# A change to a kernel

A Trainium2 kernel in raw Bass. Each change is traced through the code before it is run; then its result is given, and at the end why.

## The inputs

From the reference program:

~~~python
kernel_name = 'mk_decoder_preln_d2_seqx_r4_52ee72'
~~~

The reference program's inputs, by name, type and shape:

~~~text
x: float32 [2, 512, 512]
ctx_2048: float32 [2, 1024, 512]
L0_attn_Wq: float32 [512, 512]
L0_attn_Wk: float32 [512, 512]
L0_attn_Wv: float32 [512, 512]
L0_attn_Wo: float32 [512, 512]
L0_xattn_wq: float32 [512, 512]
L0_xattn_bq: float32 [512]
L0_xattn_wkv: float32 [1024, 512]
L0_xattn_bkv: float32 [1024]
L0_xattn_wp: float32 [512, 512]
L0_xattn_bp: float32 [512]
L0_ffn_wg: float32 [8, 512]
L0_ffn_w1: float32 [8, 512, 704]
L0_ffn_w2: float32 [8, 352, 512]
L1_attn_w_project: float32 [1536, 512]
L1_attn_w_out: float32 [512, 512]
L1_xattn_q_w: float32 [512, 2048]
L1_xattn_q_b: float32 [2048]
L1_xattn_k_w: float32 [512, 2048]
L1_xattn_k_b: float32 [2048]
L1_xattn_v_w: float32 [512, 2048]
L1_xattn_v_b: float32 [2048]
L1_xattn_ki_w: float32 [512, 2048]
L1_xattn_ki_b: float32 [2048]
L1_xattn_vi_w: float32 [512, 2048]
L1_xattn_vi_b: float32 [2048]
L1_xattn_o_w: float32 [2048, 512]
L1_xattn_o_b: float32 [512]
L1_xattn_nq_s: float32 [2048]
L1_xattn_nkt_s: float32 [2048]
L1_xattn_nki_s: float32 [2048]
L1_ffn_sw1: float32 [2, 512, 352]
L1_ffn_sb1: float32 [2, 352]
L1_ffn_sw2: float32 [2, 352, 512]
L1_ffn_sb2: float32 [2, 512]
L1_ffn_rw1: float32 [32, 512, 352]
L1_ffn_rb1: float32 [32, 352]
L1_ffn_rw2: float32 [32, 352, 512]
L1_ffn_rb2: float32 [32, 512]
L1_ffn_router_w: float32 [512, 32]
L1_ffn_router_b: float32 [32]
~~~

## The kernel

This version passes the check below. Parts that the changes do not touch are left out, as marked.

~~~python
from contextlib import ExitStack
import numpy as np
import concourse.bass as bass
from concourse import mybir
P = 128
B, S, D = 2, 512, 512
T = B * S
NT = T // P
KC = D // P
H = 16
DH = D // H
HPC = P // DH
CTX = 1024
NE0, NE1, NSH = 8, 32, 2
TOP0, TOP1 = 2, 6
F = 352
FCH = [(0, 128), (128, 128), (256, 96)]
DX = 128
INNER = H * DX
# ... lines 20 to 24 left out
ROUND = 12582912.0
# ... lines 26 to 31 left out
X_AXIS = mybir.AxisListType.X
class Stage:
    def __init__(self, nc, name):
        self.nc, self.name, self.stack, self.sems = nc, name, ExitStack(), []
    def sbuf(self, name, shape, dt=F32):
        return self.stack.enter_context(self.nc.sbuf_tensor(f"{self.name}_{name}", shape, dt))
    def sem(self, name):
        s = self.nc.alloc_semaphore(f"{self.name}_{name}")
        self.sems.append(s)
        return s
# ... lines 42 to 50 left out
def load_constants(nc, g, x, ident, ones):
    with Stage(nc, "init") as st:
        loaded = st.sem("loaded")
        cast = st.sem("cast")
        with nc.Block() as block:
            @block.sync
            def _(sp):
                sp.dma_start(g.x[:, :, :], x.rearrange("(t p) d -> p t d", p=P)).then_inc(loaded, 16)
                sp.dma_start(g.ident[:, :], ident).then_inc(loaded, 16)
                sp.dma_start(g.ones[:, :], ones).then_inc(loaded, 16)
            @block.vector
            def _(dve):
                dve.wait_ge(loaded, 48)
                nc.vector.tensor_copy(g.ident16[:, :], g.ident[:, :]).then_inc(cast, 1)
                nc.vector.memset(g.ln_eps[:, :], LN_EPS).then_inc(cast, 1)
                nc.vector.memset(g.rms_eps[:, :], RMS_EPS).then_inc(cast, 1)
                dve.wait_ge(cast, 3)
def layer_norm(nc, g, name, turn=True, rows_dram=None, prefetch=None):
    with Stage(nc, name) as st:
        stats = st.sbuf("stats", [P, NT, 6])
        mv = st.sbuf("mv", [P, NT, 2])
        std = st.sbuf("std", [P, NT])
        rstd = st.sbuf("rstd", [P, NT])
        xn = st.sbuf("xn", [P, NT, D]) if turn else g.xt[:, :, :].rearrange("p k (a d) -> p (k a) d", d=D)
        stats_done, mean_done, std_done = st.sem("stats_done"), st.sem("mean_done"), st.sem("std_done")
# ... lines 76 to 88 stand in the diff
                        sp.dma_start(rows_dram[a * P:b * P, :].rearrange("(t p) d -> p t d", p=P),
                                     xn[:, a:b, :]).then_inc(rows_stored, 16)
                    sp.wait_ge(rows_stored, 32)
            @block.vector
            def _(dve):
                for t in range(NT):
# ... lines 95 to 105 left out
            def _(act):
                act.wait_ge(mean_done, NT)
                nc.scalar.activation(std[:, :], mv[:, :, 1], ACT.Sqrt, bias=g.ln_eps[:, 0:1]).then_inc(std_done, 1)
                for t in range(NT if turn else 0):
                    act.wait_ge(turned, t + 1)
                    nc.scalar.activation(g.xt[:, :, t * P:(t + 1) * P],
                                         g.ps[:, t % 4, :].rearrange("p (k c) -> p k c", k=KC),
                                         ACT.Copy).then_inc(copied, 1)
# ... lines 114 to 123 left out
def self_attention(nc, g, name, wqkv, wo, rope, mask):
    with Stage(nc, name) as st:
# ... lines 126 to 144 left out
        with Stage(nc, name + "_out") as ou:
            made, added = ou.sem("made"), ou.sem("added")
# ... lines 147 to 159 left out
                def _(dve):
                    for t in range(NT):
                        dve.wait_ge(made, t + 1)
                        nc.vector.tensor_tensor(g.x[:, t, :], g.x[:, t, :], g.ps[:, t % 4, :],
                                                ALU.add).then_inc(added, 1)
# ... lines 165 to 168 left out
    def __init__(self, st, qk):
        self.qk = qk
        self.parts = [st.sbuf(f"parts{n}", [P, 4, S], F32R) for n in range(2)]
        self.packed = [st.sbuf(f"packed{n}", [self.ROWS, HPC, 2, S], F32R) for n in range(2)]
        self.high_done, self.low_done = st.sem("high_done"), st.sem("low_done")
        self.packed_in = [st.sem(f"packed_in{n}") for n in range(2)]
# ... lines 175 to 189 left out
def project_self(nc, g, st, w, w_loaded, rope, qk, v, wos, wo, wo_loaded, masks, mask, heads):
    made, copied = st.sem("made"), st.sem("copied")
    v_made, v_copied = st.sem("v_made"), st.sem("v_copied")
    units = [(c, b, qk[:, part, :, :], part) for part in range(2) for c in range(KC) for b in range(B)]
    RAW = 3
    if rope:
        cos, sin, swap = st.sbuf("cos", [P, S]), st.sbuf("sin", [P, S]), st.sbuf("swap", [P, P])
        raw, rc, rs = st.sbuf("raw", [P, RAW, S]), st.sbuf("rc", [P, 2, S]), st.sbuf("rs", [P, 2, S])
# ... lines 198 to 265 left out
            def _(pool):
                pool.wait_ge(r_loaded, 48)
                for j in range(len(units)):
                    pool.wait_ge(copied, j + 1)
                    if j >= 2:
                        pool.wait_ge(rotated, j - 1)
                    nc.gpsimd.tensor_tensor(rc[:, j % 2, :], raw[:, j % RAW, :], cos[:, :],
                                            ALU.mult).then_inc(cos_done, 1)
# ... lines 274 to 287 left out
def self_core(nc, g, st, heads, v, ot, masks, spare):
    NI, QB, U = B * KC, S // P, 2 * (S // P)
    N = NI * U
    SKEW, LAG, PR = 3, 2, 6
# ... lines 292 to 309 left out
        def _(sp):
            for i in range(2, NI):
                sp.wait_ge(scores, U * (i - 1))
                heads.pack(sp, i)
# ... lines 314 to 432 left out
        def _(pool):
            for u in range(N):
                i, qb, p, n = place(u)
                s = u % PR
                pool.wait_ge(rinv_done, u + 1)
                nc.gpsimd.tensor_tensor(prob[:, 2 * s:2 * s + 2, 0:n], prob[:, 2 * s:2 * s + 2, 0:n],
                                        rinv[:, s, :, 0:1].to_broadcast([P, 2, n]), ALU.mult).then_inc(prob_done, 1)
def cross_core(nc, g, st, packs, v, ot):
# ... lines 441 to 444 left out
    SHARES = ((0, 0, 0, 4, 4, 4, 4, 0), (3, 2, 2, 2, 3, 2, 2, 0))
# ... lines 446 to 537 left out
        def _(pool):
            for n in range(1, SLOTS):
                packs.put_ones(nc, n)
# ... lines 541 to 575 left out
        self.rows = st.sbuf("rows", [self.PIECES, 2, 2, P], F32R)
# ... lines 577 to 579 left out
        self.row_turned, self.row_high, self.row_low = st.sem("row_turned"), st.sem("row_high"), st.sem("row_low")
# ... lines 581 to 669 left out
    top = st.sbuf("top", [P, NT + 2 * KC])
    scale = st.sbuf("scale", [P, NT + 2 * KC])
# ... lines 672 to 678 left out
    raw, low = st.sbuf("raw", [P, HELD, S]), st.sbuf("low", [P, HELD, S], F32R)
# ... lines 680 to 685 left out
    tops, scaled, inverted, shifted, clipped = (st.sem("tops"), st.sem("scaled"), st.sem("inverted"),
                                                st.sem("shifted"), st.sem("clipped"))
    ints = st.sem("ints")
    turned, turned_done = st.sem("turned"), st.sem("turned_done")
    diag_done, row_made, row_done = st.sem("diag_done"), st.sem("row_made"), st.sem("row_done")
# ... lines 691 to 931 left out
def output_cross0(nc, g, st, ot, wpt, wp_scale, bp):
# ... lines 933 to 935 left out
    top, scale, inv = st.sbuf("top", [P, NT]), st.sbuf("scale", [P, NT]), st.sbuf("inv", [P, NT])
# ... lines 937 to 939 left out
    b_loaded, diag_done, row_made, row_done = st.sem("b_loaded"), st.sem("diag_done"), st.sem("row_made"), st.sem("row_done")
    rows, tops, scaled, inverted = st.sem("rows"), st.sem("tops"), st.sem("scaled"), st.sem("inverted")
    shifted, clipped, ints = st.sem("shifted"), st.sem("clipped"), st.sem("ints")
    turned, turned_done, made, y_done, added = (st.sem("turned"), st.sem("turned_done"), st.sem("made"),
                                                st.sem("y_done"), st.sem("added"))
    biased = st.sem("biased")
    with nc.Block() as block:
        @block.sync
        def _(sp):
            sp.dma_start(bps[:, :], bp.partition_broadcast(P)).then_inc(b_loaded, 16)
        @block.gpsimd
        def _(pool):
            pool.wait_ge(b_loaded, 16)
            for t in range(NT):
                nc.gpsimd.tensor_tensor(g.x[:, t, :], g.x[:, t, :], bps[:, :], ALU.add).then_inc(biased, 1)
# ... lines 955 to 988 left out
        def _(dve):
# ... lines 990 to 1007 left out
            for t in range(NT):
# ... lines 1009 to 1015 left out
                nc.vector.tensor_tensor(g.x[:, t, :], g.x[:, t, :], y[:, t % 2, :], ALU.add).then_inc(added, 1)
        def put(act, t):
            act.wait_ge(turned, t + 1)
            nc.scalar.activation(oqt[:, t, :, :],
                                 g.ps[:, t % 2, 0:256].bitcast(BF16).rearrange("p (k c) -> p k c", k=KC),
                                 ACT.Copy).then_inc(turned_done, 1)
        @block.scalar
        def _(act):
            act.wait_ge(row_made, 1)
            nc.scalar.activation(ws_row[:, :], g.ps[:, 7, :], ACT.Copy).then_inc(row_done, 1)
            for t in range(NT):
                act.wait_ge(clipped, t + 1)
                nc.scalar.activation(o_int[:, t, :], rounded[:, t, :], ACT.Copy, bias=-ROUND).then_inc(ints, 1)
# ... lines 1029 to 1084 stand in the diff
            then(nc.vector.tensor_tensor(logit[:, :, :], logit[:, :, :], over(inv[:, :]), ALU.mult))
            for t in range(NT):
# ... lines 1087 to 1105 stand in the diff
    b1, b2 = st.sbuf("b1", [P, NF]), st.sbuf("b2", [1, D])
    ht = st.sbuf("ht", [P, NF, T])
    w1_loaded, w2_loaded = st.sem("w1_loaded"), st.sem("w2_loaded")
    h_made = st.sem("h_made")
    h_done = st.sem("h_done")
    y_made = st.sem("y_made")
    y_added = st.sem("y_added")
    picks_added = st.sem("picks_added")
    stored = st.sem("stored")
    with nc.Block() as block:
        @block.sync
        def _(sp):
            sp.dma_start(w1[:, :, :], a["L1_ffn_sw1"][e].rearrange("(k p) f -> p k f", p=P)).then_inc(w1_loaded, 16)
            sp.dma_start(b1[:, :], a["sb1_cols"][e]).then_inc(w1_loaded, 16)
# ... lines 1120 to 1130 left out
            def _(pool):
                pool_work(pool, picks_added)
        @block.tensor
        def _(pe):
            pe.wait_ge(w1_loaded, 32)
            for u in range(HU):
                half, f = divmod(u, NF)
                f0, fn = FCH[f]
# ... lines 1139 to 1145 left out
            for t in range(NT):
# ... lines 1147 to 1154 left out
                mm.then_inc(y_made, 1)
        @block.scalar
        def _(act):
            act.wait_ge(w1_loaded, 32)
            for u in range(HU):
                half, f = divmod(u, NF)
                f0, fn = FCH[f]
                act.wait_ge(h_made, u + 1)
                nc.scalar.activation(ht[0:fn, f, half * 512:(half + 1) * 512], g.ps[0:fn, u % 4, :], ACT.Relu,
                                     bias=b1[0:fn, f:f + 1]).then_inc(h_done, 1)
        @block.vector
        def _(dve):
            def add(t):
                dve.wait_ge(y_made, t + 1)
                if add_picks is not None:
# ... lines 1170 to 1175 stand in the diff
            else:
                for t in range(HALF):
                    add_picks(dve, t, picks_added)
                for t in range(HALF):
                    add(t)
                    add_picks(dve, HALF + t, picks_added)
                for t in range(HALF, NT):
                    add(t)
# ... lines 1184 to 1291 stand in the diff
    R = 4
    NR = blocks // R
    w1s = [st.sbuf(f"w1_{n}", [P, KC, W1]) for n in range(R)]
    w2s = [st.sbuf(f"w2_{n}", [P, NF, D]) for n in range(R)]
    b1s = st.sbuf("b1s", [P, R, NF])
# ... lines 1297 to 1299 left out
    ht = st.sbuf("ht", [P, 2, NF, P])
# ... lines 1301 to 1310 left out
    h_made = st.sem("h_made")
    silu_done = st.sem("silu_done")
    h_done = st.sem("h_done")
    y_made = st.sem("y_made")
# ... lines 1315 to 1324 left out
    with nc.Block() as block:
# ... lines 1326 to 1339 left out
        def _(pool):
            def put(i, s):
# ... lines 1342 to 1470 left out
def combine(nc, g, st, top_k, places, best, y_dram, last=None):
    RING = 8
    rows = st.sbuf("rows", [P, RING, D])
    loaded = [st.sem(f"loaded{n}") for n in range(RING)]
    def gather(pool, added):
# ... lines 1476 to 1482 left out
    def add_picks(dve, t, added):
        for k in range(top_k):
            n = t * top_k + k
            dve.wait_ge(loaded[n % RING], 16 * (n // RING + 1))
            if k:
                dve.wait_ge(added, n)
            nc.vector.scalar_tensor_tensor(g.x[:, t, :], rows[:, n % RING, :], best[:, t, k:k + 1], g.x[:, t, :],
                                           ALU.mult, ALU.add).then_inc(added, 1)
# ... lines 1491 to 1493 left out
    added = st.sem("added")
    with nc.Block() as block:
        @block.gpsimd
        def _(pool):
            gather(pool, added)
        @block.vector
# ... lines 1500 to 1593 stand in the diff
    q_dram = nc.dram_tensor("q_raw", (B * H, P, S), F32, kind="Internal").ap()
    v_dram = nc.dram_tensor("v_rows", (B * H, NKT, P, DX), F32, kind="Internal").ap()
    with Stage(nc, name) as st:
        rk = st.sbuf("rk", [P, B * CTX])
        rq = st.sbuf("rq", [P, T])
        k_scale = st.sbuf("k_scale", [P, 2, B * H])
        with Stage(nc, name + "_made") as md:
# ... lines 1601 to 1614 left out
def output_cross1(nc, g, st, ot, wo, bo, o_loaded):
    RING = 2
# ... lines 1617 to 1619 left out
    head_made, made, added, biased = st.sem("head_made"), st.sem("made"), st.sem("added"), st.sem("biased")
    with nc.Block() as block:
        @block.gpsimd
        def _(pool):
            pool.wait_ge(o_loaded, 32)
            for t in range(NT):
                nc.gpsimd.tensor_tensor(g.x[:, t, :], g.x[:, t, :], bo[:, :], ALU.add).then_inc(biased, 1)
# ... lines 1627 to 1641 left out
        def _(act):
            act.wait_ge(o_loaded, 32)
            for h in range(H):
                if h >= RING:
                    act.wait_ge(head_made, h - RING + 1)
                nc.scalar.activation(o_high[:, h % RING, :, :], ot[:, h:B * H:H, :], ACT.Copy).then_inc(o_highs, 1)
                nc.scalar.activation(w_high[:, h % RING, :], wo[:, h, :], ACT.Copy).then_inc(w_highs, 1)
# ... lines 1649 to 1665 left out
def project_kq1(nc, g, st, a, ctx_high, ctx_low, k_dram, q_dram, rk, rq, k_scale):
    UH = 6
    EVEN = NIMG // 2 * 2
    NEXT = 3
    NS = B * CTX + T
# ... lines 1671 to 1675 left out
    cols = st.sbuf("cols", [P, 3, H])
    bias = st.sbuf("bias", [P, 2, 3])
    bias_put = st.sem("bias_put")
    norm_cols = st.sbuf("norm_cols", [P, 3, H])
    raw = st.sbuf("raw", [P, UH, 512])
    sums = g.xt[:, 0:NS // T, :].rearrange("p k n -> p (k n)")
# ... lines 1682 to 1690 left out
    b_loaded, made, done = st.sem("b_loaded"), st.sem("made"), st.sem("done")
    squared, summed, zeroed = st.sem("squared"), st.sem("summed"), st.sem("zeroed")
    stored = [st.sem(f"stored{n}") for n in range(UH)]
    total, rooted, inverted, scaled = st.sem("total"), st.sem("rooted"), st.sem("inverted"), st.sem("scaled")
# ... lines 1695 to 1709 left out
            def load(h):
                sp.wait_ge(w_lows, h)
                load_weights(sp, h)
# ... lines 1713 to 1886 left out
def project_v1(nc, g, st, a, ctx_high, ctx_low, v_dram):
# ... lines 1888 to 1890 left out
    EDGE, REST = divmod(NIMG, P)
    assert REST == 1
    RING = 4
# ... lines 1894 to 1896 left out
    rows = g.xt[:, 0:2, :].rearrange("p k (a n) -> p (k a) n", n=512)
    bias = g.xt[:, 2:4, :].rearrange("p k (a n) -> p k a n", n=512)
    loaded = [st.sem(f"loaded{m}") for m in range(2)]
    w_highs, w_lows = st.sem("w_highs"), st.sem("w_lows")
    made, done, edged = st.sem("made"), st.sem("done"), st.sem("edged")
# ... lines 1902 to 1956 left out
        def _(act):
            for n in range(NG):
                if n >= 2:
                    act.wait_ge(made, UT * (n - 1))
                for m in range(2):
                    act.wait_ge(loaded[m], 32 * (n + 1))
                    nc.scalar.activation(w_high[n % 2][:, m, :, :], w[:, m, :, :], ACT.Copy).then_inc(w_highs, 1)
# ... lines 1964 to 1968 left out
        def _(pool):
            pool.wait_ge(w_lows, 2)
            for n in range(1, NG):
                for m in range(2):
                    split_low(pool, nc.gpsimd, n, m)
# ... lines 1974 to 2021 left out
    turned = [st.sem(f"turned{n}") for n in range(2)]
# ... lines 2023 to 2202 left out
            def _(sp):
                sp.dma_start(out.rearrange("(t p) d -> p t d", p=P), g.x[:, :, :]).then_inc(stored, 16)
                sp.wait_ge(stored, 16)
# ... lines 2206 to 2208 left out
        def sb(name, shape, dt=F32):
            return stack.enter_context(nc.sbuf_tensor(name, shape, dt))
        g.x = sb("residual", [P, NT, D])
        g.xt = sb("normed", [P, KC, T])
        g.ident, g.ident16, g.ones = sb("identity", [P, P]), sb("identity16", [P, P], BF16), sb("all_ones", [P, P])
        g.ln_eps, g.rms_eps = sb("ln_eps", [P, 1]), sb("rms_eps", [P, 1])
        g.ps = stack.enter_context(nc.psum_tensor("ps", [P, 8, 512], F32))
# ... lines 2216 to 2260 left out
    sb1 = np.asarray(inputs["L1_ffn_sb1"])
# ... lines 2262 to 2290 left out
~~~

## The check

Each version is built for the chip and then run in the instruction-level simulator with its race detector on. The run must end, and the outputs must be finite and agree with the reference within bounds. A version can fail by a data race, a semaphore race, a deadlock, NaN or inf, wrong values, a read of memory that it has not written, or a refusal by the build. The simulator fills memory that was never written with NaN and refuses most reads of bytes that still belong to an earlier tile. The race detector takes semaphore waits and drains, with what follows from them, as order. Queue order serves between TensorE's matmuls and transposes, except in the row-tile case below; on another engine it does not order a compute instruction's write after an earlier compute instruction's read, whatever the distance. It also counts as data races, when nothing orders them, two engines on one PSUM bank and 32-partition quadrant, reads included; two matmuls from different row tiles of one tiling mode into one bank and quadrant; and two Pool instructions in which different Q7 cores both read or both write the same 16 partitions, the cores being counted from each operand's start partition. A wait on an engine's compute instruction covers its earlier compute instructions. Most reads of SBUF or PSUM bytes last written under another tensor's name are refused, padding included.

## Change 1, to the kernel above

~~~diff
--- before.py
+++ after.py
@@ -76,13 +76,14 @@
         rstd_done, normed, turned, copied = st.sem("rstd_done"), st.sem("normed"), st.sem("turned"), st.sem("copied")
         rows_stored = st.sem("rows_stored")
         with nc.Block() as block:
-            if prefetch is not None:
+            if prefetch is not None and rows_dram is None:
                 @block.sync
                 def _(sp):
                     prefetch(sp)
             if rows_dram is not None:
                 @block.sync
                 def _(sp):
+                    prefetch(sp)
                     for half in range(2):
                         a, b = half * NT // 2, (half + 1) * NT // 2
                         sp.wait_ge(normed, b)
@@ -1029,56 +1030,191 @@
                 if t >= 1:
                     put(act, t - 1)
             put(act, NT - 1)
-def router(nc, g, st, wr, bias, experts, top_k, gates, iota_e, pick, best):
-    w = st.sbuf("w", [P, KC, experts])
-    bs = st.sbuf("bs", [P, experts])
-    logit = st.sbuf("logit", [P, NT, experts])
-    top = st.sbuf("top", [P, NT])
+class RouteLoads:
+    def __init__(self, st, a, experts, wr, bias, shared, b2_rows):
+        self.a, self.wr, self.bias, self.shared, self.b2_rows, self.experts = a, wr, bias, shared, b2_rows, experts
+        self.w = st.sbuf("w", [P, KC, experts])
+        self.bs = st.sbuf("bs", [P, experts]) if bias is not None else None
+        self.iota, self.ids = st.sbuf("iota", [P, P]), st.sbuf("ids", [P, NT])
+        self.earlier = st.sbuf("earlier", [P, P])
+        self.loaded, self.tables_loaded = st.sem("route_loaded"), st.sem("tables_loaded")
+        if shared:
+            self.w1, self.w2 = st.sbuf("sw1", [P, KC, F]), st.sbuf("sw2", [P, len(FCH), D])
+            self.b1, self.b2 = st.sbuf("sb1", [P, len(FCH)]), st.sbuf("b2", [experts + 1, D])
+            self.w1_loaded, self.w2_loaded = st.sem("w1_loaded"), st.sem("w2_loaded")
+    def load(self, sp):
+        a = self.a
+        sp.dma_start(self.w[:, :, :], self.wr.rearrange("(k p) e -> p k e", p=P)).then_inc(self.loaded, 16)
+        if self.bias is not None:
+            sp.dma_start(self.bs[:, :], self.bias.partition_broadcast(P)).then_inc(self.loaded, 16)
+        sp.dma_start(self.iota[:, :], a["iota"].partition_broadcast(P)).then_inc(self.tables_loaded, 16)
+        sp.dma_start(self.ids[:, :], a["ids"]).then_inc(self.tables_loaded, 16)
+        sp.dma_start(self.earlier[:, :], a["earlier"]).then_inc(self.tables_loaded, 16)
+    def load_shared(self, sp, e):
+        a = self.a
+        sp.dma_start(self.w1[:, :, :], a["L1_ffn_sw1"][e].rearrange("(k p) f -> p k f", p=P)).then_inc(self.w1_loaded, 16)
+        sp.dma_start(self.b1[:, :], a["sb1_cols"][e]).then_inc(self.w1_loaded, 16)
+        sp.dma_start(self.b2[0:self.experts, :], self.b2_rows).then_inc(self.w2_loaded, 16)
+        sp.dma_start(self.b2[self.experts:self.experts + 1, :], a["L1_ffn_sb2"][e:e + 1, :]).then_inc(self.w2_loaded, 16)
+        sp.dma_start(self.w2[:, 0:2, :], a["L1_ffn_sw2"][e, 0:256, :].rearrange("(c p) n -> p c n", p=P)
+                     ).then_inc(self.w2_loaded, 16)
+        sp.dma_start(self.w2[0:FCH[2][1], 2, :], a["L1_ffn_sw2"][e, 256:F, :]).then_inc(self.w2_loaded, 16)
+def route(nc, g, st, r, experts, top_k, best, places, block_row, index, blocks):
+    E, NF, HALF = experts, len(FCH), NT // 2
+    shape = [P, NT, E]
+    logit, top = st.sbuf("logit", shape), st.sbuf("top", [P, NT])
     total, inv = st.sbuf("total", [P, NT]), st.sbuf("inv", [P, NT])
     at, atf = st.sbuf("at", [P, NT, 8], U32), st.sbuf("atf", [P, NT, 8])
     ksum, kinv = st.sbuf("ksum", [P, NT]), st.sbuf("kinv", [P, NT])
-    part = st.sbuf("part", [P, NT, experts])
-    iota = st.sbuf("iota", [P, experts])
-    loaded, made, exped, step = st.sem("loaded"), st.sem("made"), st.sem("exped"), st.sem("step")
-    shape = [P, NT, experts]
-    def over(a):
-        return a.rearrange("p (t o) -> p t o", o=1).to_broadcast(shape)
-    with nc.Block() as block:
-        @block.sync
-        def _(sp):
-            sp.dma_start(w[:, :, :], wr.rearrange("(k p) e -> p k e", p=P)).then_inc(loaded, 16)
-            sp.dma_start(iota[:, :], iota_e[0:experts].partition_broadcast(P)).then_inc(loaded, 16)
-            if bias is not None:
-                sp.dma_start(bs[:, :], bias.partition_broadcast(P)).then_inc(loaded, 16)
-        @block.tensor
+    pick, mine = st.sbuf("pick", [P, top_k, NT, E]), st.sbuf("mine", shape, BF16)
+    earlier16, ones16 = st.sbuf("earlier16", [P, P], BF16), st.sbuf("ones16", [P, P], BF16)
+    limits, above = st.sbuf("limits", [P, NT]), st.sbuf("above", [P, E, NT])
+    counts, need = st.sbuf("counts", [P, E]), st.sbuf("need", [P, E])
+    ends = [st.sbuf(f"ends{n}", [P, E]) for n in range(2)]
+    begin, base = st.sbuf("begin", [P, E]), st.sbuf("base", shape)
+    spread = st.sbuf("spread", [P, top_k, NT * E])
+    place, scaled = st.sbuf("place", [P, top_k * NT]), st.sbuf("scaled", [P, top_k * NT])
+    block, at_row = st.sbuf("block", [P, top_k * NT]), st.sbuf("at_row", [P, top_k * NT])
+    spots, owner = st.sbuf("spots", [P, 2, NT, P], F32R), st.sbuf("owner", [P, 2, NT, blocks])
+    tokens = st.sbuf("tokens", [P, 2, NT, blocks], F32R)
+    past, row = st.sbuf("past", [blocks, E]), st.sbuf("row", [blocks, 1])
+    made, exped, step = st.sem("made"), st.sem("exped"), st.sem("step")
+    tables, picked, counted, ranked = st.sem("tables"), st.sem("picked"), st.sem("counted"), st.sem("ranked")
+    spots_done, tokens_done, indexed = st.sem("spots_done"), st.sem("tokens_done"), st.sem("indexed")
+    row_done, row_turned, put = st.sem("row_done"), st.sem("row_turned"), st.sem("put")
+    if r.shared:
+        gates, part = st.sbuf("gates", shape), st.sbuf("part", shape)
+        gt, ht = st.sbuf("gt", [E + 1, T]), st.sbuf("ht", [P, NF, T])
+        share = st.sbuf("share", [P, 1])
+        gated, ones_put, gates_turned, gt_done = st.sem("gated"), st.sem("ones_put"), st.sem("gates_turned"), st.sem("gt_done")
+        h_made, h_done, y_made, y_added = st.sem("h_made"), st.sem("h_done"), st.sem("y_made"), st.sem("y_added")
+    def over(x):
+        return x.rearrange("p (t o) -> p t o", o=1).to_broadcast(shape)
+    def along(x, n):
+        return x.rearrange("p (t o) -> p t o", o=1).to_broadcast([P, NT, n])
+    def across(x, n):
+        return x.rearrange("p (o n) -> p o n", o=1).to_broadcast([P, NT, n])
+    with nc.Block() as blk:
+        if r.shared:
+            @blk.sync
+            def _(sp):
+                r.load_shared(sp, 0)
+        @blk.tensor
         def _(pe):
-            pe.wait_ge(loaded, 32 if bias is None else 48)
+            def hidden(u):
+                half, f = divmod(u, NF)
+                f0, fn = FCH[f]
+                if u >= 4:
+                    pe.wait_ge(h_done, u - 3)
+                for k in range(KC):
+                    mm = nc.tensor.matmul(g.ps[0:fn, 4 + u % 4, :], r.w1[:, k, f0:f0 + fn],
+                                          g.xt[:, k, half * 512:(half + 1) * 512], start=(k == 0), stop=(k == KC - 1))
+                mm.then_inc(h_made, 1)
+            def outputs(t):
+                if t >= 4:
+                    pe.wait_ge(y_added, t - 3)
+                nc.tensor.matmul(g.ps[:, 4 + t % 4, :], gt[:, t * P:(t + 1) * P], r.b2[:, :], start=True, stop=False)
+                for f, (f0, fn) in enumerate(FCH):
+                    mm = nc.tensor.matmul(g.ps[:, 4 + t % 4, :], ht[0:fn, f, t * P:(t + 1) * P], r.w2[0:fn, f, :],
+                                          start=False, stop=(f == NF - 1))
+                mm.then_inc(y_made, 1)
+            pe.wait_ge(r.loaded, 16 if r.bias is None else 32)
             for t in range(NT):
                 for k in range(KC):
-                    mm = nc.tensor.matmul(g.ps[:, 0, t * experts:(t + 1) * experts], g.xt[:, k, t * P:(t + 1) * P],
-                                          w[:, k, :], start=(k == 0), stop=(k == KC - 1))
+                    mm = nc.tensor.matmul(g.ps[:, 0, t * E:(t + 1) * E], g.xt[:, k, t * P:(t + 1) * P], r.w[:, k, :],
+                                          start=(k == 0), stop=(k == KC - 1))
             mm.then_inc(made, 1)
-        @block.scalar
+            if r.shared:
+                pe.wait_ge(r.w1_loaded, 32)
+                for u in range(2 * NF):
+                    hidden(u)
+            pe.wait_ge(tables, 2)
+            pe.wait_ge(counted, 1)
+            for t in range(NT):
+                for j in range(t + 1):
+                    nc.tensor.matmul(g.ps[:, 1, t * E:(t + 1) * E], earlier16[:, :] if j == t else ones16[:, :],
+                                     mine[:, j, :], start=(j == 0), stop=(j == t))
+            for j in range(NT):
+                mm = nc.tensor.matmul(g.ps[:, 2, 0:E], ones16[:, :], mine[:, j, :], start=(j == 0), stop=(j == NT - 1))
+            mm.then_inc(ranked, 1)
+            if r.shared:
+                pe.wait_ge(gated, 2 * top_k - 1)
+                for t in range(NT):
+                    mm = nc.tensor.transpose(g.ps[0:E, 3 * (t // HALF), t % HALF * P:(t % HALF + 1) * P], gates[:, t, :],
+                                             g.ident[:, :])
+                mm.then_inc(gates_turned, 1)
+                pe.wait_ge(r.w2_loaded, 64)
+                pe.wait_ge(h_done, 2 * NF)
+                pe.wait_ge(ones_put, 1)
+                pe.wait_ge(gt_done, 2)
+                for t in range(HALF):
+                    outputs(t)
+            for k in range(top_k):
+                pe.wait_ge(spots_done, k + 1)
+                pe.wait_ge(tokens_done, k + 1)
+                for t in range(NT):
+                    mm = nc.tensor.matmul(g.ps[:, 0, 0:blocks], spots[:, k % 2, t, :], tokens[:, k % 2, t, :],
+                                          start=(k == 0 and t == 0), stop=(k == top_k - 1 and t == NT - 1))
+                mm.then_inc(indexed, 1)
+            pe.wait_ge(row_done, 1)
+            nc.tensor.transpose(g.ps[0:1, 2, 0:blocks], row[:, :], g.ident[0:blocks, 0:blocks]).then_inc(row_turned, 1)
+            if r.shared:
+                for t in range(HALF, NT):
+                    outputs(t)
+        @blk.scalar
         def _(act):
             act.wait_ge(step, 3)
             nc.scalar.activation(logit[:, :, :], logit[:, :, :], ACT.Exp).then_inc(exped, 1)
-        @block.vector
+            if r.shared:
+                act.wait_ge(r.w1_loaded, 32)
+                for u in range(2 * NF):
+                    half, f = divmod(u, NF)
+                    f0, fn = FCH[f]
+                    act.wait_ge(h_made, u + 1)
+                    nc.scalar.activation(ht[0:fn, f, half * 512:(half + 1) * 512], g.ps[0:fn, 4 + u % 4, :], ACT.Relu,
+                                         bias=r.b1[0:fn, f:f + 1]).then_inc(h_done, 1)
+                act.wait_ge(gates_turned, 1)
+                for half in range(2):
+                    nc.scalar.activation(gt[0:E, half * 512:(half + 1) * 512], g.ps[0:E, 3 * half, :], ACT.Copy,
+                                         scale=float(NSH)).then_inc(gt_done, 1)
+        if r.shared:
+            @blk.gpsimd
+            def _(pool):
+                nc.gpsimd.memset(gt[E:E + 1, :], 1.0).then_inc(ones_put, 1)
+                pool.wait_ge(ones_put, 1)
+                pool.wait_ge(picked, 1)
+                for k in range(top_k):
+                    if k:
+                        pool.wait_ge(gated, 2 * k - 1)
+                    ins = nc.gpsimd.tensor_tensor(gates[:, :, :] if k == 0 else part[:, :, :], pick[:, k],
+                                                  best[:, :, k:k + 1].to_broadcast(shape), ALU.mult)
+                    ins.then_inc(gated, 1)
+                    if k:
+                        pool.wait_ge(gated, 2 * k)
+                        nc.gpsimd.tensor_tensor(gates[:, :, :], gates[:, :, :], part[:, :, :], ALU.add).then_inc(gated, 1)
+        @blk.vector
         def _(dve):
             done = [0]
             def then(ins):
                 ins.then_inc(step, 1)
                 done[0] += 1
                 dve.wait_ge(step, done[0])
-            raw = g.ps[:, 0, 0:NT * experts].rearrange("p (t e) -> p t e", t=NT)
             dve.wait_ge(made, 1)
-            if bias is None:
+            raw = g.ps[:, 0, 0:NT * E].rearrange("p (t e) -> p t e", t=NT)
+            if r.bias is None:
                 then(nc.vector.tensor_copy(logit[:, :, :], raw))
             else:
-                dve.wait_ge(loaded, 48)
+                dve.wait_ge(r.loaded, 32)
                 then(nc.vector.tensor_tensor(logit[:, :, :], raw,
-                                             bs[:, :].rearrange("p (o e) -> p o e", o=1).to_broadcast(shape), ALU.add))
+                                             r.bs[:, :].rearrange("p (o e) -> p o e", o=1).to_broadcast(shape), ALU.add))
             then(nc.vector.tensor_reduce(top[:, :], logit[:, :, :], X_AXIS, ALU.max))
             then(nc.vector.tensor_tensor(logit[:, :, :], logit[:, :, :], over(top[:, :]), ALU.subtract))
+            dve.wait_ge(r.tables_loaded, 48)
+            nc.vector.tensor_copy(earlier16[:, :], r.earlier[:, :]).then_inc(tables, 1)
+            nc.vector.memset(ones16[:, :], 1.0).then_inc(tables, 1)
+            if r.shared:
+                nc.vector.memset(share[:, :], 1.0 / NSH).then_inc(tables, 1)
+            then(nc.vector.tensor_scalar(limits[:, :], r.iota[:, 0:NT], float(P), None, ALU.mult))
             dve.wait_ge(exped, 1)
             then(nc.vector.tensor_reduce(total[:, :], logit[:, :, :], X_AXIS, ALU.add))
             then(nc.vector.reciprocal(inv[:, :], total[:, :]))
@@ -1087,19 +1223,73 @@
                 then(nc.vector.max(best[:, t, :], logit[:, t, :]))
                 then(nc.vector.max_index(at[:, t, :], best[:, t, :], logit[:, t, :]))
             then(nc.vector.tensor_copy(atf[:, :, :], at[:, :, :]))
+            for k in range(top_k):
+                then(nc.vector.tensor_tensor(pick[:, k],
+                                             r.iota[:, 0:E].rearrange("p (o e) -> p o e", o=1).to_broadcast(shape),
+                                             atf[:, :, k:k + 1].to_broadcast(shape), ALU.is_equal))
+            with nc.allow_low_precision(reason="sums of zeros and a single one are exact"):
+                nc.vector.tensor_reduce(mine[:, :, :], pick[:, :, :, :].rearrange("p k t e -> p t e k"), X_AXIS,
+                                        ALU.add).then_inc(counted, 1)
             then(nc.vector.tensor_reduce(ksum[:, :], best[:, :, 0:top_k], X_AXIS, ALU.add))
             then(nc.vector.tensor_scalar(ksum[:, :], ksum[:, :], TOPK_EPS, None, ALU.add))
             then(nc.vector.reciprocal(kinv[:, :], ksum[:, :]))
             then(nc.vector.tensor_tensor(best[:, :, :], best[:, :, :],
                                          kinv[:, :].rearrange("p (t o) -> p t o", o=1).to_broadcast([P, NT, 8]), ALU.mult))
+            nc.vector.tensor_copy(kinv[:, :], ksum[:, :]).then_inc(picked, 1)
+            dve.wait_ge(ranked, 1)
+            then(nc.vector.tensor_copy(counts[:, :], g.ps[:, 2, 0:E]))
+            then(nc.vector.tensor_tensor(above[:, :, :],
+                                         counts[:, :].rearrange("p (e o) -> p e o", o=1).to_broadcast([P, E, NT]),
+                                         limits[:, :].rearrange("p (o n) -> p o n", o=1).to_broadcast([P, E, NT]),
+                                         ALU.is_gt))
+            then(nc.vector.tensor_reduce(need[:, :], above[:, :, :], X_AXIS, ALU.add))
+            then(nc.vector.tensor_copy(ends[0][:, :], need[:, :]))
+            w, n = 1, 0
+            while w < E:
+                then(nc.vector.tensor_copy(ends[1 - n][:, 0:w], ends[n][:, 0:w]))
+                then(nc.vector.tensor_tensor(ends[1 - n][:, w:E], ends[n][:, w:E], ends[n][:, 0:E - w], ALU.add))
+                w, n = 2 * w, 1 - n
+            end = ends[n]
+            then(nc.vector.tensor_tensor(begin[:, :], end[:, :], need[:, :], ALU.subtract))
+            then(nc.vector.tensor_scalar(begin[:, :], begin[:, :], float(P), None, ALU.mult))
+            then(nc.vector.tensor_tensor(base[:, :, :], g.ps[:, 1, 0:NT * E].rearrange("p (t e) -> p t e", t=NT),
+                                         begin[:, :].rearrange("p (o e) -> p o e", o=1).to_broadcast(shape), ALU.add))
+            then(nc.vector.tensor_tensor(spread[:, :, :], pick[:, :, :, :].rearrange("p k t e -> p k (t e)"),
+                                         base[:, :, :].rearrange("p (o t) e -> p o (t e)", o=1).to_broadcast(
+                                             [P, top_k, NT * E]), ALU.mult))
+            then(nc.vector.tensor_reduce(place[:, :], spread[:, :, :].rearrange("p k (t e) -> p (k t) e", t=NT), X_AXIS,
+                                         ALU.add))
+            then(nc.vector.tensor_scalar(scaled[:, :], place[:, :], 1.0 / P, -0.5 * (P - 1) / P, ALU.mult, ALU.add))
+            then(nc.vector.tensor_scalar(scaled[:, :], scaled[:, :], ROUND, None, ALU.add))
+            then(nc.vector.tensor_scalar(block[:, :], scaled[:, :], -ROUND, None, ALU.add))
+            then(nc.vector.scalar_tensor_tensor(at_row[:, :], block[:, :], -float(P), place[:, :], ALU.mult, ALU.add))
             for k in range(top_k):
-                then(nc.vector.tensor_tensor(pick[:, k], iota[:, :].rearrange("p (o e) -> p o e", o=1).to_broadcast(shape),
-                                             atf[:, :, k:k + 1].to_broadcast(shape), ALU.is_equal))
-                then(nc.vector.tensor_tensor(gates if k == 0 else part[:, :, :], pick[:, k],
-                                             best[:, :, k:k + 1].to_broadcast(shape), ALU.mult))
-                if k:
-                    then(nc.vector.tensor_tensor(gates, gates, part[:, :, :], ALU.add))
-def shared_expert(nc, g, st, a, e, share, pool_work=None, top_k=0, add_picks=None, out=None):
+                if k >= 2:
+                    dve.wait_ge(indexed, k - 1)
+                cols = slice(k * NT, (k + 1) * NT)
+                then(nc.vector.tensor_tensor(owner[:, k % 2, :, :], across(r.iota[:, 0:blocks], blocks),
+                                             along(block[:, cols], blocks), ALU.is_equal))
+                nc.vector.tensor_tensor(tokens[:, k % 2, :, :], owner[:, k % 2, :, :], along(r.ids[:, :], blocks),
+                                        ALU.mult).then_inc(tokens_done, 1)
+                nc.vector.tensor_tensor(spots[:, k % 2, :, :], across(r.iota[:, :], P), along(at_row[:, cols], P),
+                                        ALU.is_equal).then_inc(spots_done, 1)
+            then(nc.vector.tensor_tensor(past[:, :], r.ids[0:blocks, 0:1].to_broadcast([blocks, E]), end[0:blocks, :],
+                                         ALU.is_ge))
+            then(nc.vector.tensor_reduce(row[:, :], past[:, :], X_AXIS, ALU.add))
+            nc.vector.tensor_scalar(row[:, :], row[:, :], float(E - 1), None, ALU.min).then_inc(row_done, 1)
+            nc.vector.tensor_copy(places[:, :], place[:, :]).then_inc(put, 1)
+            dve.wait_ge(indexed, top_k)
+            nc.vector.tensor_copy(index[:, :], g.ps[:, 0, 0:blocks]).then_inc(put, 1)
+            dve.wait_ge(row_turned, 1)
+            nc.vector.tensor_copy(block_row[:, :], g.ps[0:1, 2, 0:blocks]).then_inc(put, 1)
+            if r.shared:
+                dve.wait_ge(tables, 3)
+                for t in range(NT):
+                    dve.wait_ge(y_made, t + 1)
+                    nc.vector.scalar_tensor_tensor(g.x[:, t, :], g.ps[:, 4 + t % 4, :], share[:, 0:1], g.x[:, t, :],
+                                                   ALU.mult, ALU.add).then_inc(y_added, 1)
+            dve.wait_ge(put, 3)
+def shared_expert(nc, g, st, a, e, share, share_set, pool_work=None, top_k=0, add_picks=None, out=None):
     NF, HALF = len(FCH), NT // 2
     HU = 2 * NF
     w1, w2 = st.sbuf("w1", [P, KC, F]), st.sbuf("w2", [P, NF, D])
@@ -1170,6 +1360,8 @@
                     dve.wait_ge(picks_added, top_k * (t + 1))
                 nc.vector.scalar_tensor_tensor(g.x[:, t, :], g.ps[:, 4 + t % 4, :], share[:, 0:1], g.x[:, t, :],
                                                ALU.mult, ALU.add).then_inc(y_added, 1)
+            nc.vector.memset(share[:, :], 1.0 / NSH).then_inc(share_set, 1)
+            dve.wait_ge(share_set, 1)
             if add_picks is None:
                 for t in range(NT):
                     add(t)
@@ -1184,108 +1376,6 @@
 def blocks_bound(experts, top_k):
     most = (T * top_k + experts * (P - 1)) // P
     return -(-most // 4) * 4
-def place_tokens(nc, g, st, a, experts, top_k, pick, places, block_row, blocks, zeros_stored, table):
-    mine = st.sbuf("mine", [P, NT, experts])
-    earlier = st.sbuf("earlier", [P, P])
-    iota = st.sbuf("iota", [P, P])
-    limits = st.sbuf("limits", [P, NT])
-    above = st.sbuf("above", [P, experts, NT])
-    counts = st.sbuf("counts", [P, experts])
-    need = st.sbuf("need", [P, experts])
-    ends = [st.sbuf(f"ends{n}", [P, experts]) for n in range(2)]
-    begin = st.sbuf("begin", [P, experts])
-    base = st.sbuf("base", [P, NT, experts])
-    spread = st.sbuf("spread", [P, top_k, NT * experts])
-    place = st.sbuf("place", [P, top_k * NT])
-    past = st.sbuf("past", [1, blocks, experts])
-    row = st.sbuf("row", [1, blocks])
-    zeros = st.sbuf("zeros", [P, blocks])
-    loaded, step, ranked, zeroed = st.sem("loaded"), st.sem("step"), st.sem("ranked"), st.sem("zeroed")
-    with nc.Block() as block:
-        @block.sync
-        def _(sp):
-            sp.dma_start(earlier[:, :], a["earlier"]).then_inc(loaded, 16)
-            sp.dma_start(iota[:, :], a["iota"].partition_broadcast(P)).then_inc(loaded, 16)
-            sp.wait_ge(zeroed, 1)
-            sp.dma_start(table.rearrange("(p n) o -> p (n o)", p=P), zeros[:, :]).then_inc(zeros_stored, 16)
-        @block.gpsimd
-        def _(pool):
-            nc.gpsimd.memset(zeros[:, :], 0.0).then_inc(zeroed, 1)
-        @block.tensor
-        def _(pe):
-            pe.wait_ge(loaded, 32)
-            pe.wait_ge(step, 1)
-            for t in range(NT):
-                for j in range(t + 1):
-                    nc.tensor.matmul(g.ps[:, 1, t * experts:(t + 1) * experts],
-                                     earlier[:, :] if j == t else g.ones[:, :], mine[:, j, :], start=(j == 0),
-                                     stop=(j == t))
-            for j in range(NT):
-                mm = nc.tensor.matmul(g.ps[:, 2, 0:experts], g.ones[:, :], mine[:, j, :], start=(j == 0),
-                                      stop=(j == NT - 1))
-            mm.then_inc(ranked, 1)
-        @block.vector
-        def _(dve):
-            done = [0]
-            def then(ins):
-                ins.then_inc(step, 1)
-                done[0] += 1
-                dve.wait_ge(step, done[0])
-            then(nc.vector.tensor_reduce(mine[:, :, :], pick.rearrange("p k t e -> p t e k"), X_AXIS, ALU.add))
-            dve.wait_ge(loaded, 32)
-            then(nc.vector.tensor_scalar(limits[:, :], iota[:, 0:NT], float(P), None, ALU.mult))
-            dve.wait_ge(ranked, 1)
-            then(nc.vector.tensor_copy(counts[:, :], g.ps[:, 2, 0:experts]))
-            then(nc.vector.tensor_tensor(above[:, :, :],
-                                         counts[:, :].rearrange("p (e o) -> p e o", o=1).to_broadcast([P, experts, NT]),
-                                         limits[:, :].rearrange("p (o n) -> p o n", o=1).to_broadcast([P, experts, NT]),
-                                         ALU.is_gt))
-            then(nc.vector.tensor_reduce(need[:, :], above[:, :, :], X_AXIS, ALU.add))
-            then(nc.vector.tensor_copy(ends[0][:, :], need[:, :]))
-            w, n = 1, 0
-            while w < experts:
-                then(nc.vector.tensor_copy(ends[1 - n][:, 0:w], ends[n][:, 0:w]))
-                then(nc.vector.tensor_tensor(ends[1 - n][:, w:experts], ends[n][:, w:experts], ends[n][:, 0:experts - w],
-                                             ALU.add))
-                w, n = 2 * w, 1 - n
-            end = ends[n]
-            then(nc.vector.tensor_tensor(begin[:, :], end[:, :], need[:, :], ALU.subtract))
-            then(nc.vector.tensor_scalar(begin[:, :], begin[:, :], float(P), None, ALU.mult))
-            then(nc.vector.tensor_tensor(base[:, :, :],
-                                         g.ps[:, 1, 0:NT * experts].rearrange("p (t e) -> p t e", t=NT),
-                                         begin[:, :].rearrange("p (o e) -> p o e", o=1).to_broadcast([P, NT, experts]),
-                                         ALU.add))
-            then(nc.vector.tensor_tensor(spread[:, :, :], pick.rearrange("p k t e -> p k (t e)"),
-                                         base[:, :, :].rearrange("p (o t) e -> p o (t e)", o=1).to_broadcast(
-                                             [P, top_k, NT * experts]), ALU.mult))
-            then(nc.vector.tensor_reduce(place[:, :], spread[:, :, :].rearrange("p k (t e) -> p (k t) e", t=NT), X_AXIS,
-                                         ALU.add))
-            then(nc.vector.tensor_copy(places[:, :], place[:, :]))
-            then(nc.vector.tensor_tensor(past[:, :, :],
-                                         iota[0:1, 0:blocks].rearrange("p (b o) -> p b o", o=1).to_broadcast(
-                                             [1, blocks, experts]),
-                                         end[0:1, :].rearrange("p (o e) -> p o e", o=1).to_broadcast(
-                                             [1, blocks, experts]), ALU.is_ge))
-            then(nc.vector.tensor_reduce(row[:, :], past[:, :, :], X_AXIS, ALU.add))
-            then(nc.vector.tensor_scalar(row[:, :], row[:, :], float(experts - 1), None, ALU.min))
-            then(nc.vector.tensor_copy(block_row[:, :], row[:, :]))
-def place_tokens_back(nc, g, st, table, blocks, scattered, top_k, index):
-    rows = st.sbuf("rows", [blocks, P])
-    loaded, turned, done = st.sem("loaded"), st.sem("turned"), st.sem("done")
-    with nc.Block() as block:
-        @block.sync
-        def _(sp):
-            sp.wait_ge(scattered, 16 * top_k * NT)
-            sp.dma_start(rows[:, :], table.rearrange("(n p) o -> n (p o)", p=P)).then_inc(loaded, 16)
-        @block.tensor
-        def _(pe):
-            pe.wait_ge(loaded, 16)
-            nc.tensor.transpose(g.ps[:, 0, 0:blocks], rows[:, :], g.ident[0:blocks, 0:blocks]).then_inc(turned, 1)
-        @block.vector
-        def _(dve):
-            dve.wait_ge(turned, 1)
-            nc.vector.tensor_copy(index[:, :], g.ps[:, 0, 0:blocks]).then_inc(done, 1)
-            dve.wait_ge(done, 1)
 def experts_by_block(nc, g, st, w1, w2, b1_cols, gated, blocks, block_row, index, rows_dram, y_dram):
     NF = len(FCH)
     W1 = 2 * F if gated else F
@@ -1500,94 +1590,28 @@
         def _(dve):
             for t in range(NT):
                 add_picks(dve, t, added)
-def scatter_tokens(nc, pool, top_k, ids, places, table, zeros_stored, scattered):
-    pool.wait_ge(zeros_stored, 16)
-    for n in range(top_k * NT):
-        nc.gpsimd.indirect_dma_start(table[:, :], bass.IndirectOffsetOnAxis(ap=places[:, n:n + 1], axis=0),
-                                     ids[:, n % NT:n % NT + 1], None).then_inc(scattered, 16)
 def moe(nc, g, name, a, experts, top_k, wr, br, w1, w2, b1_cols, b2_rows, gated, shared=False, out=None):
     blocks = blocks_bound(experts, top_k)
-    table = nc.dram_tensor(name + "_table", (blocks * P, 1), F32, kind="Internal").ap()
     y_dram = nc.dram_tensor(name + "_y", (blocks * P, D), F32, kind="Internal").ap()
     rows_dram = nc.dram_tensor(name + "_rows", (T, D), F32, kind="Internal").ap()
-    layer_norm(nc, g, name + "_ln", rows_dram=rows_dram)
     with Stage(nc, name) as st:
-        gates = st.sbuf("gates", [P, NT, experts])
         best = st.sbuf("best", [P, NT, 8])
         places = st.sbuf("places", [P, top_k * NT], U32)
         block_row = st.sbuf("block_row", [1, blocks], U32)
         index = st.sbuf("index", [P, blocks], U32)
-        ids = st.sbuf("ids", [P, NT])
         share = st.sbuf("share", [P, 1])
-        zeros_stored, scattered, ids_loaded = st.sem("zeros_stored"), st.sem("scattered"), st.sem("ids_loaded")
-        with Stage(nc, name + "_pick") as pi:
-            pick = pi.sbuf("pick", [P, top_k, NT, experts])
+        with Stage(nc, name + "_loads") as lo:
+            r = RouteLoads(lo, a, experts, wr, br, shared, b2_rows)
+            layer_norm(nc, g, name + "_ln", rows_dram=rows_dram, prefetch=r.load)
             with Stage(nc, name + "_route") as ro:
-                router(nc, g, ro, wr, br, experts, top_k, gates[:, :, :], a["iota"], pick, best)
-            with Stage(nc, name + "_place") as pl:
-                place_tokens(nc, g, pl, a, experts, top_k, pick[:, :, :, :], places, block_row, blocks, zeros_stored, table)
-        with Stage(nc, name + "_ids") as il:
-            set_ = il.sem("set")
-            with nc.Block() as block:
-                @block.sync
-                def _(sp):
-                    sp.dma_start(ids[:, :], a["ids"]).then_inc(ids_loaded, 16)
-                    sp.wait_ge(ids_loaded, 16)
-                @block.vector
-                def _(dve):
-                    nc.vector.memset(share[:, :], 1.0 / NSH).then_inc(set_, 1)
-                    dve.wait_ge(set_, 1)
-        def scatter(pool, _=None):
-            scatter_tokens(nc, pool, top_k, ids, places, table, zeros_stored, scattered)
-        if shared:
-            with Stage(nc, name + "_shared0") as sh:
-                shared_expert(nc, g, sh, a, 0, share, pool_work=scatter)
-            with Stage(nc, name + "_bias") as bi:
-                second_biases(nc, g, bi, experts, gates, b2_rows)
-        else:
-            with nc.Block() as block:
-                @block.gpsimd
-                def _(pool):
-                    scatter(pool)
-        with Stage(nc, name + "_back") as bk:
-            place_tokens_back(nc, g, bk, table, blocks, scattered, top_k, index)
+                route(nc, g, ro, r, experts, top_k, best, places, block_row, index, blocks)
         with Stage(nc, name + "_blocks") as bl:
             experts_by_block(nc, g, bl, w1, w2, b1_cols, gated, blocks, block_row, index, rows_dram, y_dram)
         with Stage(nc, name + "_sum") as su:
+            share_set = su.sem("share_set")
             def beside_shared(gather, add_picks):
-                shared_expert(nc, g, su, a, 1, share, gather, top_k, add_picks, out)
+                shared_expert(nc, g, su, a, 1, share, share_set, gather, top_k, add_picks, out)
             combine(nc, g, su, top_k, places, best, y_dram, beside_shared if shared else None)
-def second_biases(nc, g, st, experts, gates, b2_rows):
-    b2 = st.sbuf("b2", [experts, D])
-    gt = st.sbuf("gt", [experts, T])
-    loaded, turned, done, made, added = (st.sem("loaded"), st.sem("turned"), st.sem("done"), st.sem("made"),
-                                         st.sem("added"))
-    with nc.Block() as block:
-        @block.sync
-        def _(sp):
-            sp.dma_start(b2[:, :], b2_rows).then_inc(loaded, 16)
-        @block.tensor
-        def _(pe):
-            for t in range(NT):
-                mm = nc.tensor.transpose(g.ps[0:experts, t // 4, t % 4 * P:(t % 4 + 1) * P], gates[:, t, :], g.ident[:, :])
-            mm.then_inc(turned, 1)
-            pe.wait_ge(loaded, 16)
-            pe.wait_ge(done, 1)
-            for t in range(NT):
-                if t >= 4:
-                    pe.wait_ge(added, t - 3)
-                nc.tensor.matmul(g.ps[:, 4 + t % 4, :], gt[:, t * P:(t + 1) * P], b2[:, :], start=True,
-                                 stop=True).then_inc(made, 1)
-        @block.scalar
-        def _(act):
-            act.wait_ge(turned, 1)
-            nc.scalar.activation(gt[:, :], g.ps[0:experts, 0:2, :].rearrange("p a n -> p (a n)"),
-                                 ACT.Copy).then_inc(done, 1)
-        @block.vector
-        def _(dve):
-            for t in range(NT):
-                dve.wait_ge(made, t + 1)
-                nc.vector.tensor_tensor(g.x[:, t, :], g.x[:, t, :], g.ps[:, 4 + t % 4, :], ALU.add).then_inc(added, 1)
 def cross_attention1(nc, g, name, a):
     NKT = CTX // P
     k_dram = nc.dram_tensor("k_raw", (B * H, P, CTX), F32, kind="Internal").ap()
~~~

### Trace

1. Hunks in order.
- `layer_norm`: with `rows_dram` set, SP calls `prefetch(sp)` before the row stores.
- `RouteLoads`: tiles `w, bs, iota, ids, earlier`, and for shared `w1, w2, b1, b2`; semaphores `loaded`, `tables_loaded`, `w1_loaded`, `w2_loaded`.
- `route`: replaces `router`, `place_tokens`, `place_tokens_back`, `second_biases` and shared expert 0. PSUM banks 0 to 7, five engines, one block.
- `shared_expert`: `share` is set there under `share_set`.
- Removed: the DRAM table, its scatter and read-back. `moe` is rewired.

2. Loads. `prefetch` with `rows_dram` None keeps the old branch. The only printed call with `rows_dram` passes `r.load`, so no None is called. `loaded` gets 16 for `w`, and 16 more for `bs` if present; PE waits 16 or 32, the full sum. `tables_loaded` gets 48 and DVE waits 48. `w1_loaded` is 32; `w2_loaded` has four DMAs, 64. Full totals are what the Trainium skill's DMA page requires, since intermediate counts say nothing of which bytes landed.

3. Shapes. For E=32, top 6: (6144+4064)//128 = 79, so `blocks` = 80. For E=8, top 2: 23, so 24. Both fit `iota[:, 0:blocks]` and 128 partitions. `NT * E` is 256 or 64, inside one 512-column bank. `b2` has 33 rows, 0..31 from `b2_rows` and 32 from `sb2`; `gt` likewise, with ACT writing 0..31 and Pool writing row 32. Both are fully written before the K=33 matmul: `w2_loaded` 64, `ones_put` 1, `gt_done` 2. Of `w2` chunk 2 only 96 rows are loaded, and the read is `r.w2[0:fn, f, :]` with fn=96. New tiles in `route` total roughly 55 KiB, beside 15 KiB of loads and 32 KiB of residual and `xt`; far from 208 KiB as far as the printed tiles go.

4. Bank 0. Logits are written by PE, `made`, then read by DVE in step 1. Next PE writer (shared): gate transposes after `gated` 11, which descends from `picked`, later than the DVE read. ACT reads banks 0 and 3; PE waits `gt_done` 2 before any index matmul into bank 0. DVE reads the index after `indexed` reaches `top_k`. Without shared, the next writer waits `spots_done` 1, also past the logit read. Is another `start=True` issued into bank 0 inside the long index group? Only t=0, k=0 has it, and `outputs(0..3)` came before in banks 4 to 7.

5. Banks 1 and 2. Ranks and counts are finished at `ranked`; DVE reads both later. PE returns to bank 2 only after `row_done`, which follows those reads through `then`. Bank 1 has no second writer.

6. Banks 4 to 7. `hidden(u)` for u=0..3 is free; u=4 waits `h_done` 1, u=5 waits 2. ACT first waits `step` 3 (bias add, reduce, subtract), all available after `made`. `outputs` waits `h_done` 6, so ACT has left these banks. t=4 waits `y_added` 1, t=7 waits 4; DVE reads t only after `y_made` t+1. No overlap.

7. Could the five engines wait in a circle? DVE blocks on `exped`, `ranked`, `indexed`, `row_turned`, `y_made`. `ranked` needs hidden work and `counted`, issued by DVE earlier. `indexed` needs PE past the gates, whose source `picked` DVE issues before its `ranked` wait, and past `outputs(0..3)`, which have no `y_added` wait. For k=2, DVE wants `indexed` 1, and PE has tokens and spots for k=0. Later `outputs(4)` follows `row_turned`. No cycle.

8. Ring of two in `spots`, `tokens`, `owner`. k=5 writes slot 1 after `indexed` 4, so PE has finished k=3. Is `owner` overwritten under the earlier `tokens` read? `indexed` for k-2 followed PE's `tokens_done` wait for it, so that DVE read is complete. `tokens` reads `owner` after `then(...)`.

9. Pool. The memset starts at partition 32, so its first core covers partitions which another core covers in the next instruction; `pool.wait_ge(ones_put, 1)` separates them. `gated`: k=0 gives 1; k=1 waits 1, gives 2, waits 2, gives 3; k=5 waits 9, ends at 11 = 2*6-1. `part` is rewritten only after the add which read it. No PSUM operand appears on Pool. `picked` sits on a DVE copy issued after the `best` multiply was awaited.

10. Arithmetic. place/128 - 127/256 for remainder 0 is -0.496 and for 127 is +0.496, both rounding to the block number; the sum with `ROUND` is stored by its own instruction. `at_row` is place - 128*block. The matmul then gives, at (row, block), the single token id, and 0 in unused slots, as the zeroed table did. Does F32R spoil an id? Ids to 1023 need ten significant bits; the Trainium skill does not give F32R's width, and the kernel's high/low splits show it is narrower than fp32. Ten bits is a modest demand. `mine` in BF16 holds 0 or 1, exact, under `allow_low_precision`. Biases: 0.5*(2*gates·b2 + sb2 + h·w2) matches the old separate additions.

11. `row`: `ids[0:blocks, 0:1]` must be the partition number. `ids` was scattered as token ids with t as column, and `rows_dram` is `(t p)`, so column 0 is p; the host line is left out. `end` is equal on all partitions because counts come through `ones16`. The transpose of `[80, 1]` gives `[1, 80]`.

12. Block end. DVE's last `put` wait precedes the `y_added` instructions, so no printed wait covers the last g.x writes. Does a later stage meet them? On g.x, the next DVE user waits `share_set` 1, an increment of a later DVE instruction, which covers them. For bank reuse, every PE write in the next stage lies behind the block exit, whose code belongs to the builder; the same question arises for `combine`, whose last `add_picks` has no printed wait. This stays a small residual.

13. Removed waits: `scattered`, `zeros_stored`, `ids_loaded` served the table alone. `places` and `index` end under `put` 3. `share` in the sum stage is written and waited before `add`.

14. Nothing followed to a failure. The riskiest access is the index group in bank 0, reused after logits and gates; `pe.wait_ge(gt_done, 2)` closes it against ACT and `dve.wait_ge(indexed, top_k)` against DVE. Doubt remains over F32R width and the block exit. The forecast is a pass.

Verdict before the run: it passes the check (chance of passing: 77 in 100).

### Result

The version passed the check. It also gave the right result on a Trainium2 chip.

## Why change 1 passed

A near version failed with a data race:

~~~text
RaceCondition: Single-core race (core 0)
READ(moe1_route_gates) without proper synchronization with prior op WRITE(moe1_route_gates) which is Pool instruction #659, but this READ is only synchronized with Pool instructions through #649.
Prior Instruction I-17789 :  PL TensorTensor wait:S[moe1_route_gated]>=10 out=[dt.float32@moe1_route_gates_set:[[256, 128], [1, 256]]] in=[dt.float32@moe1_route_gates_set:[[256, 128], [1, 256]], dt.float32@moe1_route_part_set:[[256, 128], [1, 256]]] op=AluOpType.add  update:S[moe1_route_gated]++1
[cut]
~~~

From that version to this one:

~~~diff
--- before.py
+++ after.py
@@ -1139,5 +1139,5 @@
             mm.then_inc(ranked, 1)
             if r.shared:
-                pe.wait_ge(gated, 1)
+                pe.wait_ge(gated, 2 * top_k - 1)
                 for t in range(NT):
                     mm = nc.tensor.transpose(g.ps[0:E, 3 * (t // HALF), t % HALF * P:(t % HALF + 1) * P], gates[:, t, :],
~~~

The fragile place is the gate accumulation on Pool, which PE reads in the same block. Pool writes `gates` once for k=0 and then rewrites it in place for every later k, each instruction incrementing `gated`: one increment for k=0 and two for each of k=1 to 5, so 11 for `top_k` 6. PE transposes `gates[:, t, :]` into banks 0 and 3, and only `pe.wait_ge(gated, 2 * top_k - 1)` places that read after the last add.

The near version waited `pe.wait_ge(gated, 1)`, which only the k=0 multiply meets. Its message names a write of `moe1_route_gates`, Pool instruction #659, an add that itself waited `gated` >= 10 and so makes the eleventh increment. The read was ordered only through #649, ten Pool instructions earlier, which fits the first increment. The reader is likely the PE transpose, the wait of which is the sole differing line.

The rule comes from the code's counts and the message: a wait covers only the instructions up to the increment it names. The same wait also keeps PE off bank 0 until long after DVE read the logits, since `picked` comes later on DVE.

The trace in hindsight. The forecast was right. Steps 4 and 9 together decided it: step 9 counted `gated` to "11 = 2*6-1", which recounts as 1 + 5*2, and step 4 placed the transposes "after `gated` 11". They used the count for bank 0 and for Pool's own rewrites; that PE's read of `gates` must follow the eleventh increment was left implicit. 

Step 3's block counts recount: 10208//128 = 79, rounded to 80, and 3064//128 = 23, rounded to 24.

Step 10 rested on a guess about F32R width and step 11 on a left-out host line for `ids`; the pass, also on a chip, settles both for these inputs. The doubt in step 12 about the block exit is settled for the detector. One sentence of step 12 is false: `dve.wait_ge(put, 3)` stands after the `y_added` instructions, not before them. It is the third `put` increment that precedes them, so the step's conclusion that no printed wait covers the last `g.x` writes still holds.

To carry over. When a tile is accumulated in place by a loop on one engine and read by another in the same block, count the semaphore's increments through the last rewrite and check that the reader waits for that number, not for the first.
